# A change to a kernel

A Trainium2 kernel in raw Bass. Each change is traced through the code before it is run; then its result is given, and at the end why.

## The inputs

From the reference program:

~~~python
kernel_name = 'mk_conv_attn_hybrid_d2_conv_nhwc128_8b78d5'
~~~

The reference program's inputs, by name, type and shape:

~~~text
x: float32 [4, 32, 128, 128]
L0_conv_key_w: float32 [1, 16, 16, 9, 2]
L0_conv_key_skip_w: float32 [1, 16]
L0_conv_key_skip_b: float32 [16]
L0_conv_query_w: float32 [1, 16, 16, 9, 2]
L0_conv_query_skip_w: float32 [1, 16]
L0_conv_query_skip_b: float32 [16]
L0_conv_value_w: float32 [1, 16, 16, 9, 2]
L0_conv_value_skip_w: float32 [1, 16]
L0_conv_value_skip_b: float32 [16]
L0_conv_proj_w: float32 [16, 1, 32, 17, 2]
L0_conv_proj_skip_w: float32 [16, 1]
L0_conv_proj_skip_b: float32 [1]
L0_conv_norm1_g: float32 [1]
L0_conv_norm1_b: float32 [1]
L0_conv_attn_norm_g: float32 [1]
L0_conv_attn_norm_b: float32 [1]
L0_conv_norm2_g: float32 [1]
L0_conv_norm2_b: float32 [1]
L0_conv_mixer_w1: float32 [1, 1, 32, 17, 2]
L0_conv_mixer_skip_w1: float32 [1, 1]
L0_conv_mixer_skip_b1: float32 [1]
L0_conv_mixer_norm_g1: float32 [1]
L0_conv_mixer_norm_b1: float32 [1]
L0_conv_mixer_w2: float32 [1, 1, 32, 17, 2]
L0_conv_mixer_skip_w2: float32 [1, 1]
L0_conv_mixer_skip_b2: float32 [1]
L0_conv_mixer_norm_g2: float32 [1]
L0_conv_mixer_norm_b2: float32 [1]
L0_conv_mixer_out_g: float32 [1]
L0_conv_mixer_out_b: float32 [1]
L1_attn_rotation_params: float32 [16384]
L1_attn_entangle_params: float32 [16384]
L1_attn_Wq: float32 [128, 128]
L1_attn_Wk: float32 [128, 128]
L1_attn_Wv: float32 [128, 128]
L1_ffn_router_w: float32 [128, 8]
L1_ffn_router_b: float32 [8]
L1_ffn_expert_w: float32 [8, 128, 128]
L1_ffn_expert_b: float32 [8, 128]
~~~

## The kernel

This version passes the check below. Parts that the changes do not touch are left out, as marked.

~~~python
from contextlib import ExitStack
import numpy as np
# ... lines 3 to 8 stand in the diff
P = 128
NB, NT, NH, NW = 4, 32, 128, 128
NI = NB * NT
HEADS = 16
K33 = 33
FQ = 2 * K33
K17 = 17
FM = 2 * K17
ROWS = 2 * K17
NM = ROWS * K17
# ... lines 19 to 21 left out
GRP = 4
NG = NI // GRP
# ... lines 24 to 26 left out
D = 128
SEQ = NT * NH
KT = SEQ // P
QC = 512
NQC = SEQ // QC
# ... lines 32 to 37 left out
def tables():
# ... lines 39 to 48 left out
    low = np.zeros((ROWS, K17))
# ... lines 50 to 52 left out
    low[0, 0] = 1
# ... lines 54 to 74 left out
class Chain:
    def __init__(self, eng, sem):
        self.eng, self.sem, self.n, self.off = eng, sem, 0, 0
    def step(self, ins):
        ins.then_inc(self.sem, 1)
        self.n += 1
        self.eng.wait_ge(self.sem, self.off + self.n)
    def enter(self, it, per):
        self.before, self.per = self.n, per
# ... lines 84 to 87 left out
        self.off = 0
def reached(eng, sem, value):
    if not (isinstance(value, int) and value <= 0):
        eng.wait_ge(sem, value)
def over(ap, axis, n):
    shape = list(ap.shape)
    return ap.unsqueeze(axis).to_broadcast(shape[:axis] + [n] + shape[axis:])
def semaphores(nc, held, stage, names):
    made = {n: nc.alloc_semaphore(f"{stage}_{n}") for n in names.split()}
    held.extend(made.values())
# ... lines 98 to 105 stand in the diff
    m.keep = keep
    m.ident = keep[:, 0:P]
    m.tie = keep[:, P:].rearrange("p (i j) -> p i j", i=EXPERTS)
    small = sb(ctx, "small", [P, 208])
    m.sc = small[:, 0:len(SCALARS)]
    m.skips = small[:, 32:96]
    m.biases = small[:, 96:144]
    m.col = small[:, 144:176]
    m.gram = small[:, 176:208]
    m.ps = [ctx.enter_context(nc.psum_tensor(f"bank{i}", [P, 512], F32)) for i in range(8)]
    with ExitStack() as l0:
        c0 = where['dft'][0]
        m.tab = sb(l0, "table", [P, where['var'][1] - c0])
        def tab(name, rows=P):
            lo, hi = where[name]
            return m.tab[0:rows, lo - c0:hi - c0]
        m.dft = tab('dft')
        m.dft17 = m.dft.rearrange("p (s k) -> p s k", s=2)[:, :, 0:K17]
        m.rows, m.cols, m.batch, m.low, m.var = tab('rows', FM), tab('cols', FM), tab('batch'), tab('low'), tab('var')
        pair = sb(l0, "pair", [P, 2, 2 * NM])
        m.wraw = pair[0:64, 0, :].rearrange("p (r k c) -> p r k c", r=ROWS, c=2)
        m.weff = pair[0:64, 1, :].rearrange("p (c m) -> p c m", c=2)
        m.feat = pair[:, 0, :].rearrange("p (x y) -> p x y", x=FM)
# ... lines 129 to 140 left out
        m.turned = r[:, :]
# ... lines 142 to 156 left out
    m.mixD = b[:, 2048:2176]
    m.mixT = b[:, 2176:2304]
    m.mixA = b[:, 2304:2432]
    m.score, m.expo, m.prob = (b[:, 10496 + 512 * i:11008 + 512 * i].rearrange("p (h s) -> p h s", h=HEADS)
                               for i in range(3))
    m.dcq = b[0:1, 12804:13316].rearrange("p (h s) -> p h s", h=HEADS)
    m.dck = b[0:1, 13316:15364].rearrange("p (h t) -> p h t", h=HEADS)
    m.wk = b[:, 15364:16384]
    m.zprod = b[:, 0:4096].rearrange("p (s k h t) -> p s k h t", s=2, k=4, h=4)
# ... lines 166 to 181 stand in the diff
        m.lnT = sb(l2, "normed_T", [P, 2, GRP, P])
        m.rw = sb(l2, "router_weights", [P, EXPERTS])
        m.rb = sb(l2, "router_biases", [P, EXPERTS])
        m.eb = sb(l2, "expert_biases", [EXPERTS, D])
        m.gT = sb(l2, "gates_T", [EXPERTS, 2, GRP, P])
        m.pa = sb(l2, "scaled_a", [P, 2, 4, D])
        m.pb = sb(l2, "scaled_b", [P, 2, 4, D])
        m.pc = sb(l2, "scaled_sum", [P, 2, 4, D])
        m.y = sb(l2, "group_result", [P, 2, GRP, D])
# ... lines 191 to 193 left out
        m.fac = sb(l2, "row_factors", [P, 4, NI])
    return m
def stage_tokens(nc, held, m, ins, tok, const):
    s = semaphores(nc, held, "tokens", "tables x weights cleared scalars v sums averaged added rooted stored ready")
    x = ins['x'].rearrange("b t h w -> (b t) h w")
    Q = NH // 4
    nt = m.keep.shape[1]
    with nc.Block() as block:
        @block.sync
        def _(sp):
            for q in range(4):
                sp.dma_start(m.a[:, q * Q:q * Q + Q, :], x[:, q * Q:q * Q + Q, :]).then_inc(s.x, 16)
            sp.wait_ge(s.ready, 1)
            for q in range(4):
                sp.dma_start(tok[:, q * Q:q * Q + Q, :], m.a[:, q * Q:q * Q + Q, :]).then_inc(s.stored, 16)
            sp.wait_ge(s.stored, 64)
        @block.gpsimd
        def _(pool):
            pool.memset(m.wraw, 0.0).then_inc(s.cleared, 1)
            pool.memset(m.mixw, 0.0).then_inc(s.cleared, 1)
            pool.memset(m.turned, 0.0)
        @block.scalar
        def _(act):
# ... lines 217 to 219 left out
            with nc.allow_non_contiguous_dma(reason="skip weights and biases, a few numbers"):
                for i, n in enumerate(SCALARS):
                    src = ins[n]
                    if len(src.shape) == 2:
                        src = src.rearrange("a b -> (a b)")
                    act.dma_start(m.sc[:, i:i + 1], src.partition_broadcast(P)).then_inc(s.scalars, 16)
                for i, n in enumerate(['query', 'key', 'value', 'proj']):
                    w = ins[f'L0_conv_{n}_skip_w'].rearrange("a b -> (a b)")
                    act.dma_start(m.skips[:, 16 * i:16 * i + 16], w.partition_broadcast(P)).then_inc(s.scalars, 16)
                    if n == 'proj':
                        w = ins['L0_conv_proj_w'][:, 0]
                        act.dma_start(m.wraw[48:64, 0:16], w[:, 0:16]).then_inc(s.weights, 16)
                        act.dma_start(m.wraw[48:64, K17 + 1:ROWS], w[:, 31:15:-1]).then_inc(s.weights, 16)
# ... lines 233 to 236 left out
                    act.dma_start(m.wraw[16 * i:16 * i + 16, 0:8, 0:9], w[:, 0:8]).then_inc(s.weights, 16)
                    act.dma_start(m.wraw[16 * i:16 * i + 16, K17 + 1:K17 + 9, 0:9], w[:, 15:7:-1])\
                        .then_inc(s.weights, 16)
                load_mixer(act, m, ins, 1, s.weights)
            act.wait_ge(s.added, 1)
            act.activation(m.spare[:, 320:352], m.spare[:, 320:352], ACT.Sqrt).then_inc(s.rooted, 1)
            act.wait_ge(s.added, 2)
            act.activation(m.col[:, 4:5], m.col[:, 3:4], ACT.Sqrt).then_inc(s.rooted, 1)
            act.wait_ge(s.tables, 32)
            act.wait_ge(s.weights, 16 * 10)
            act.wait_ge(s.scalars, 16 * (len(SCALARS) + 7))
        @block.tensor
        def _(pe):
            pe.wait_ge(s.tables, 32)
            pe.wait_ge(s.sums, 1)
            pe.matmul(m.ps[0][:, 0:32], m.batch, m.spare[:, 192:224], start=True, stop=True).then_inc(s.averaged, 1)
            pe.wait_ge(s.sums, 2)
            pe.matmul(m.ps[1][:, 0:32], m.batch, m.spare[:, 352:384], start=True, stop=True).then_inc(s.averaged, 1)
        @block.vector
        def _(vec):
# ... lines 257 to 260 left out
            sq = m.spare[:, 448:512].rearrange("p (g k) -> p g k", g=32)
# ... lines 262 to 277 left out
            vec.tensor_scalar(rstd, m.ps[1][:, 0:32], EPS, None, ALU.add).then_inc(s.added, 1)
            vec.wait_ge(s.rooted, 1)
# ... lines 280 to 291 left out
            vec.tensor_scalar(m.col[:, 3:4], m.col[:, 3:4], EPS, None, ALU.add).then_inc(s.added, 1)
            vec.wait_ge(s.rooted, 2)
# ... lines 294 to 298 left out
def load_mixer(eng, m, ins, i, sem):
    w = ins[f'L0_conv_mixer_w{i}'][0, 0]
    eng.dma_start(m.mixw[:, 0:16], w[0:16].partition_broadcast(P)).then_inc(sem, 16)
    eng.dma_start(m.mixw[:, K17 + 1:ROWS], w[31:15:-1].partition_broadcast(P)).then_inc(sem, 16)
def stage_forward(nc, held, m, tok):
    s = semaphores(nc, held, "forward", "in0 in1 in2 in3 first copied second scaled v")
# ... lines 305 to 308 left out
    with nc.Block() as block:
        @block.sync
        def _(sp):
            def body(it):
                for u in range(UN):
                    g = it * UN + u
                    reached(sp, s.first, g - UN + 1)
                    sp.dma_start(m.load[:, u], tok_img[:, bass.ds(g * GRP, GRP), :]).then_inc(arrived[u], 16)
            body(0)
            with sp.Fori(1, NG // UN) as it:
                body(it)
# ... lines 320 to 341 left out
        def _(act):
            with act.Fori(0, NG // UN) as it:
                for u in range(UN):
                    g = it * UN + u
                    act.wait_ge(s.first, g + 1)
                    act.copy(m.half33[:, bass.ds(g * GRP, GRP), :],
                             m.ps[u % 2][:, 0:GRP * FQ].rearrange("p (t x) -> p t x", t=GRP)).then_inc(s.copied, 1)
        @block.vector
        def _(vec):
            c = Chain(vec, s.v)
            for r in range(rounds):
                vec.wait_ge(s.second, r + 1)
                vec.tensor_scalar(m.ft[:, r * per:r * per + per, :].rearrange("p x y -> p (x y)"),
                                  m.ps[4 + r % 4][:, 0:per * FQ], m.col[:, 0:1], None, ALU.mult)\
                    .then_inc(s.scaled, 1)
            vec.wait_ge(s.scaled, rounds)
            c.step(vec.tensor_scalar(m.ft[:, 0, 0:1], m.ft[:, 0, 0:1], m.col[:, 1:2], None, ALU.add))
# ... lines 359 to 365 left out
    c.step(vec.scalar_tensor_tensor(out=im[:, 0:K17], in0=sc, scalar=-1.0, in1=cs, op0=ALU.mult, op1=ALU.subtract))
def stage_modes(nc, held, m):
    s = semaphores(nc, held, "modes", "v modes weights high turned copied gram")
    R2 = 2.0 ** 0.5
    wt = m.weff.rearrange("p c (r k) -> p c r k", r=ROWS)
# ... lines 371 to 458 left out
def stage_weights(nc, held, m):
    s = semaphores(nc, held, "weights", "v")
    w = weight_views(m)
    with nc.Block() as block:
        @block.vector
        def _(vec):
# ... lines 465 to 471 left out
            low = over(m.low, 2, HEADS)
# ... lines 473 to 516 left out
def stage_scores(nc, held, m):
    s = semaphores(nc, held, "scores", "v a p0 p1 p2 p3 used done sub exp cleared probs turned copied mixed mixc")
# ... lines 519 to 521 left out
    with nc.Block() as block:
        def operands(k, j):
            a, part = left[j]
# ... lines 525 to 573 left out
        def _(act):
            for k in range(LOWT):
                if k:
                    act.wait_ge(s.used, 4 * (k - 1) + 4)
                a, part = left[3]
# ... lines 579 to 611 left out
def stage_mix(nc, held, m, mix):
# ... lines 613 to 617 left out
    with nc.Block() as block:
# ... lines 619 to 649 left out
        def _(act):
            for k, (m0, n) in enumerate(MT):
                act.wait_ge(s.turned, k + 1)
                src = m.ps[k % 3][:, 0:2 * P].rearrange("p (c n) -> p c n", c=2)[:, :, 0:n]
                act.copy(m.modes[:, :, m0:m0 + n], src).then_inc(s.copied, 1)
            copy_coefficients(act, m, s, len(MT))
        @block.sync
        def _(sp):
            sp.wait_ge(s.added, NCH)
            for q in range(4):
                sp.dma_start(mix[:, 32 * q:32 * q + 32, :], m.a[:, 32 * q:32 * q + 32, :]).then_inc(s.stored, 16)
            sp.wait_ge(s.stored, 64)
        @block.vector
        def _(vec):
# ... lines 664 to 670 left out
            for i, (k, q) in enumerate(steps):
# ... lines 672 to 674 left out
                for j, (part, u) in enumerate([(0, w.ur), (1, w.ui), (0, w.ui), (1, w.ur)]):
                    src = m.ps[2 * (i % 3) + part][0:n, :].rearrange("p (h t) -> p h t", h=4)
                    ins = vec.tensor_tensor(m.zprod[0:n, i % 2, j], src, over(u[0:n, k, 4 * q:4 * q + 4], 2, P), ALU.mult)
# ... lines 678 to 707 left out
    return vec.scalar_tensor_tensor(out=g[:, 0, :, 1], in0=ip, scalar=-1.0, in1=im_, op0=ALU.mult, op1=ALU.subtract)
# ... lines 709 to 734 left out
def banked(m, bank):
    return m.ps[bank][:, :].rearrange("p (t w) -> p t w", t=GRP)
def stage_inverse(nc, held, m, kind, mix=None, ins=None):
# ... lines 738 to 858 left out
    sc1, bi1, sc2, bi2, sa, sb = (m.aff[:, i, :] for i in range(6))
# ... lines 860 to 863 left out
        def _(pe):
            pe.wait_ge(s.ones, 1)
            for i, src in enumerate([total, t]):
                pe.wait_ge(s.sums, i + 1)
                pe.matmul(m.ps[i][:, 0:P], ones, src, start=True, stop=True).then_inc(s.summed, 1)
        @block.scalar
        def _(act):
            for i, (dst, src) in enumerate([(root, var), (root2, t)][:2 if kind == 'proj' else 1]):
                act.wait_ge(s.added, i + 1)
                act.activation(dst, src if i else root, ACT.Sqrt).then_inc(s.rooted, 1)
# ... lines 874 to 906 left out
def stage_attended(nc, held, m):
    s = semaphores(nc, held, "attended", "normed staged first copied")
    with nc.Block() as block:
        @block.vector
        def _(vec):
            def step(t, u):
# ... lines 913 to 919 left out
                if live(g):
                    vec.wait_ge(s.first, g + 1)
                    vec.tensor_copy(m.half17[:, bass.ds(g * GRP, GRP), :],
                                    m.ps[u % 2][:, 0:GRP * FM].rearrange("p (t x) -> p t x", t=GRP))\
                        .then_inc(s.copied, 1)
            sweep(vec, step, 2)
        @block.scalar
        def _(act):
            def step(t, u):
                act.wait_ge(s.normed, t + 1)
                reached(act, s.first, t - 1)
                for j in range(GRP):
                    img = bass.ds(t * GRP + j, 1)
                    e = act.activation(m.ust[:, u % 2, j, :], m.b[:, img, :].rearrange("p a w -> p (a w)"), ACT.Identity,
                                       scale=m.aff[:, 2, img], bias=m.aff[:, 3, img])
                e.then_inc(s.staged, 1)
            sweep(act, step, 0)
        @block.tensor
        def _(pe):
            def step(t, u):
                pe.wait_ge(s.staged, t + 1)
                reached(pe, s.copied, t - 1)
                for j in range(GRP):
                    mm = pe.matmul(m.ps[u % 2][:, j * FM:j * FM + FM], m.ust[:, u % 2, j, :], m.dft17,
                                   start=True, stop=True)
                mm.then_inc(s.first, 1)
            sweep(pe, step, 0)
def stage_mixer(nc, held, m, i):
    s = semaphores(nc, held, f"mixer{i}", "v second added rooted coef turned copied")
# ... lines 949 to 953 left out
    var, root, fac, con = (m.col[:, 16 + j:17 + j] for j in range(4))
    with nc.Block() as block:
        @block.tensor
        def _(pe):
            for r, (lo, hi) in enumerate(rounds):
                for xf in range(lo, hi):
                    mm = pe.matmul(m.ps[r][:, (xf - lo) * FM:(xf - lo) * FM + FM], m.half17[:, :, xf], m.dft17,
                                   start=True, stop=True)
                mm.then_inc(s.second, 1)
            turn_coefficients(pe, m, s, 0)
        @block.scalar
        def _(act):
            act.wait_ge(s.added, 1)
            act.activation(root, var, ACT.Sqrt).then_inc(s.rooted, 1)
            copy_coefficients(act, m, s, 0)
        @block.vector
        def _(vec):
# ... lines 971 to 989 left out
            vec.tensor_scalar(var, var, EPS, None, ALU.add).then_inc(s.added, 1)
            vec.wait_ge(s.rooted, 1)
# ... lines 992 to 996 left out
def stage_residual(nc, held, m, ins):
    s = semaphores(nc, held, "residual", "in0 in1 in2 in3 normed partly whole")
# ... lines 999 to 1001 left out
    with nc.Block() as block:
        @block.sync
        def _(sp):
            def body(it):
                for u in range(UN):
                    g = it * UN + u
                    reached(sp, s.whole, g - UN + 1)
                    sp.dma_start(load[:, u], x_img[:, bass.ds(g * GRP, GRP), :]).then_inc(arrived[u], 16)
# ... lines 1010 to 1013 left out
        def _(act):
            def step(t, u):
                for j in range(GRP):
                    img = bass.ds(t * GRP + j, 1)
                    a = m.a[:, img, :].rearrange("p a w -> p (a w)")
                    e = act.activation(a, a, ACT.Identity, scale=m.aff[:, 0, img], bias=m.aff[:, 1, img])
                e.then_inc(s.normed, 1)
            sweep(act, step, 0)
        @block.gpsimd
        def _(pool):
            def body(it):
                for u in range(UN):
                    g = it * UN + u
                    pool.wait_ge(arrived[u], (it + 1) * 16)
                    pool.tensor_tensor(group(m.b, g), group(m.b, g), load[:, u], ALU.add).then_inc(s.partly, 1)
            with pool.Fori(0, NG // UN) as it:
                body(it)
        @block.vector
        def _(vec):
            def step(t, u):
                if live(t):
                    reached(vec, s.whole, t)
                    vec.wait_ge(s.normed, t + 1)
# ... lines 1037 to 1039 left out
                if live(g):
                    if isinstance(g, int) and g == NG - 1:
                        vec.wait_ge(s.whole, NG)
                    for j in range(GRP):
                        img = bass.ds(g * GRP + j, 1)
                        vec.bn_stats(m.stat[:, img, :], m.b[:, img, :])
            sweep(vec, step, 1)
def row_factors(vec, c, st, fac, factor, rooted):
    mean, dev, t, q = (fac[:, i, :] for i in range(4))
    vec.tensor_tensor(t, st[:, :, 1], st[:, :, 4], ALU.add)
    c.step(vec.tensor_tensor(dev, st[:, :, 1], st[:, :, 4], ALU.subtract))
    vec.tensor_scalar(mean, t, 0.5, None, ALU.mult)
    c.step(vec.tensor_scalar(dev, dev, 0.5, None, ALU.mult))
    c.step(vec.tensor_tensor(dev, dev, dev, ALU.mult))
    c.step(vec.tensor_tensor(q, st[:, :, 2], st[:, :, 5], ALU.add))
    c.step(vec.scalar_tensor_tensor(out=dev, in0=q, scalar=1.0 / D, in1=dev, op0=ALU.mult, op1=ALU.add))
    vec.tensor_scalar(dev, dev, EPS, None, ALU.add).then_inc(factor, 1)
# ... lines 1057 to 1068 stand in the diff
            for i, n in enumerate(names):
                src = ins[n]
                if len(src.shape) == 1:
                    src = src.rearrange("(d e) -> d e", d=D)
                sp.dma_start(raw[:, i, :], src).then_inc(s.loaded, 16)
# ... lines 1074 to 1079 stand in the diff
            pe.wait_ge(s.mapsc, 1)
            for i in (0, 1):
                mm = pe.matmul(m.ps[6][:, i * D:i * D + D], rawT[:, i, :], rawT[:, 2 + i, :], start=True, stop=True)
            mm.then_inc(s.maps, 1)
            def step(t, u):
                pe.wait_ge(s.staged, t + 1)
                reached(pe, s.copied, t - 1)
                for j in range(GRP):
                    mm = pe.transpose(m.ps[u % 2][:, j * P:j * P + P], ln[:, u % 2, j, :], m.ident)
                mm.then_inc(s.turnedr, 1)
            sweep(pe, step, 0)
        @block.scalar
        def _(act):
            act.wait_ge(s.factor, 1)
            act.activation(fac[:, 1], fac[:, 1], ACT.Sqrt).then_inc(s.rooted, 1)
            def step(t, u):
                act.wait_ge(s.turnedr, t + 1)
                act.copy(group(m.a, t), banked(m, u % 2)).then_inc(s.copied, 1)
            sweep(act, step, 0)
        @block.vector
        def _(vec):
            c = Chain(vec, s.v)
# ... lines 1102 to 1107 stand in the diff
            vec.wait_ge(s.maps, 1)
            vec.wait_ge(s.mapsc, 1)
            vec.tensor_copy(m.maps[:, 0:2, :].rearrange("p k d -> p (k d)"), m.ps[6][:, 0:2 * D])
            vec.tensor_copy(m.maps[:, 2, :], rawT[:, 4, :])
            def step(t, u):
                reached(vec, s.turnedr, t - 1)
                for j in range(GRP):
                    img = t * GRP + j
                    e = vec.tensor_scalar(ln[:, u % 2, j, :], m.b[:, bass.ds(img, 1), :], fac[:, 0, bass.ds(img, 1)],
                                          fac[:, 1, bass.ds(img, 1)], ALU.subtract, ALU.mult)
                e.then_inc(s.staged, 1)
# ... lines 1119 to 1266 stand in the diff
    out_img = out.rearrange("b t h w -> h (b t) w")
    ONE = 1
    stored = [s.stored0, s.stored1]
    with nc.Block() as block:
        @block.sync
        def _(sp):
            with nc.allow_non_contiguous_dma(reason="weights of the experts, once"):
                sp.dma_start(m.w8[:, :].rearrange("p (e c) -> p e c", e=EXPERTS),
                             ins['L1_ffn_expert_w'].rearrange("e d c -> d e c")).then_inc(s.loaded, 16)
                sp.dma_start(m.rw[:, :], ins['L1_ffn_router_w']).then_inc(s.loaded, 16)
                sp.dma_start(m.rb[:, :], ins['L1_ffn_router_b'].partition_broadcast(P)).then_inc(s.loaded, 16)
                sp.dma_start(m.eb[:, :], ins['L1_ffn_expert_b']).then_inc(s.loaded, 16)
            with sp.Fori(0, NG // 2) as it:
                for u in (0, 1):
                    g = it * 2 + u
                    sp.wait_ge(s.result, g + 1)
                    sp.dma_start(out_img[:, bass.ds(g * GRP, GRP), :], m.y[:, u]).then_inc(stored[u], 16)
# ... lines 1284 to 1286 left out
        def _(pe):
            pe.wait_ge(s.loaded, 64)
            def experts(g, u, tiles):
                for j in tiles:
# ... lines 1291 to 1296 left out
                    mm.then_inc(s.tiles, 1)
            def step(t, u):
                if live(t):
                    pe.wait_ge(s.normed, t + 1)
# ... lines 1301 to 1303 left out
                    mm.then_inc(s.turned, 1)
# ... lines 1305 to 1312 left out
                if live(t):
                    pe.wait_ge(s.copied, t + 1)
# ... lines 1315 to 1329 left out
        def _(act):
            act.wait_ge(s.factor, 1)
            act.activation(m.fac[:, 1], m.fac[:, 1], ACT.Sqrt).then_inc(s.rooted, 1)
            def scale(g, u, tiles):
                for j in tiles:
                    n = g * GRP + j
                    act.wait_ge(s.tiles, n + 1)
# ... lines 1337 to 1341 left out
            def step(t, u):
                if live(t):
                    act.wait_ge(s.turned, t + 1)
                    reached(act, s.tiles, (t - 1) * GRP)
                    act.copy(m.lnT[:, u % 2], banked(m, 0)).then_inc(s.copied, 1)
# ... lines 1347 to 1349 left out
                if live(t):
                    act.wait_ge(s.shifted, t + 1)
                    act.activation(m.gt[:, u % 2, 1], m.gt[:, u % 2, 1], ACT.Exp).then_inc(s.exp, 1)
# ... lines 1353 to 1360 left out
        def _(pool):
            with pool.Fori(0, NI // 2) as it:
                for u in (0, 1):
                    n = it * 2 + u
                    pool.wait_ge(s.scaled_a, n + 1)
                    pool.wait_ge(s.scaled_b, n + 1)
                    pool.wait_ge(s.reduced, ONE + it * 2)
                    pool.tensor_tensor(m.pc[:, u], m.pa[:, u], m.pb[:, u], ALU.add).then_inc(s.scaled_sum, 1)
        @block.vector
        def _(vec):
            c = Chain(vec, s.v)
            vec.sem_inc(s.reduced, ONE)
            vec.wait_ge(s.loaded, 64)
            row_factors(vec, c, m.st, m.fac, s.factor, s.rooted)
            def normed(t, u):
# ... lines 1376 to 1380 left out
                e.then_inc(s.normed, 1)
            def weigh(g, u, tiles, before):
                for j in tiles:
                    n = g * GRP + j
                    vec.wait_ge(s.tiles, n + 1)
                    reached(vec, s.scaled_sum, n - 1)
                    src = m.ps[4 + 2 * (j % 2)][:, :].rearrange("p (e c) -> p e c", e=4)
# ... lines 1388 to 1449 left out
        held = []
# ... lines 1451 to 1482 left out
def kernel(**inputs):
# ... lines 1484 to 1487 left out
    for name in NAMES:
        a = np.ascontiguousarray(inputs[name])
        arrays[f"in_{name}"] = a
        ins[name] = nc.dram_tensor(f"in_{name}", a.shape, mybir.dt.from_np(a.dtype), kind="ExternalInput").ap()
# ... lines 1492 to 1498 left out
~~~

## The check

Each version is built for the chip and then run in the instruction-level simulator with its race detector on. The run must end, and the outputs must be finite and agree with the reference within bounds. A version can fail by a data race, a semaphore race, a deadlock, NaN or inf, wrong values, a read of memory that it has not written, or a refusal by the build. The simulator fills memory that was never written with NaN and refuses most reads of bytes that still belong to an earlier tile.

## Change 1, to the kernel above

~~~diff
--- before.py
+++ after.py
@@ -3,6 +3,8 @@
 import concourse.bass as bass
 from concourse import mybir
 F32 = mybir.dt.float32
+F32R = mybir.dt.float32r
+F16 = mybir.dt.float16
 ALU = mybir.AluOpType
 ACT = mybir.ActivationFunctionType
 AX = mybir.AxisListType
@@ -98,8 +100,8 @@
     return Names(made)
 def memory(nc, ctx, where):
     m = Views()
-    def sb(scope, name, shape):
-        return scope.enter_context(nc.sbuf_tensor(name, shape, F32))
+    def sb(scope, name, shape, dtype=F32):
+        return scope.enter_context(nc.sbuf_tensor(name, shape, dtype))
     m.a = sb(ctx, "images_a", [P, NI, NW])
     m.b = sb(ctx, "images_b", [P, NI, NW])
     keep = sb(ctx, "keep", [P, where['tie'][1]])
@@ -166,16 +168,23 @@
     m.zsum = b[:, 4096:8192].rearrange("p (c h t) -> p c h t", c=2, h=HEADS)
     m.st = sb(ctx, "row_stats", [P, NI, 6])
     with ExitStack() as l1:
-        m.kT = sb(l1, "keys_T", [P, SEQ])
-        m.qT = sb(l1, "queries_T", [P, SEQ])
-        m.q2 = sb(l1, "query_norms", [P, SEQ])
-        m.v = sb(l1, "values", [P, KT, D + 1])
+        m.scratch = sb(l1, "normed_scratch", [P, 3072])
+    with ExitStack() as l1:
+        m.kH = sb(l1, "keys_high", [P, SEQ], F32R)
+        m.kL = sb(l1, "keys_low", [P, SEQ], F32R)
+        m.v = sb(l1, "values", [P, KT, 2 * D + 2], F16)
+        m.qH = sb(l1, "queries_high", [P, 2, QC], F32R)
+        m.qL = sb(l1, "queries_low", [P, 2, QC], F32R)
+        m.q2 = sb(l1, "query_norms", [P, 2, QC])
         m.dist = sb(l1, "distances", [P, 2, QC])
-        m.prb = sb(l1, "weights", [P, 2, QC])
+        m.wt = sb(l1, "weights", [P, 2, QC])
+        m.wH = sb(l1, "weights_high", [P, 2, QC], F16)
+        m.wL = sb(l1, "weights_low", [P, 2, QC], F16)
         m.maps = sb(l1, "maps", [P, 3, D])
+        m.unit = sb(l1, "value_units", [P, D])
+        m.halves = sb(l1, "halves", [P, P])
         m.k2 = sb(l1, "key_norms", [P, KT])
         m.rden = sb(l1, "reciprocals", [P, 8])
-        m.halves = sb(l1, "halves", [P, P])
     with ExitStack() as l2:
         m.ln = sb(l2, "normed", [P, 2, GRP, D])
         m.w8 = sb(l2, "expert_weights", [P, EXPERTS * D])
@@ -1057,12 +1066,13 @@
     vec.wait_ge(rooted, 1)
     c.step(vec.reciprocal(dev, dev))
 def stage_normed(nc, held, m, ins):
-    s = semaphores(nc, held, "normed", "v loaded turned mapsc maps done rooted factor staged turnedr copied")
+    s = semaphores(nc, held, "normed", "v loaded turned mapsc maps done rooted factor staged turnedr copied scaled units")
     names = ['L1_attn_rotation_params', 'L1_attn_entangle_params', 'L1_attn_Wq', 'L1_attn_Wk', 'L1_attn_Wv']
-    raw = m.kT[:, 0:640].rearrange("p (k d) -> p k d", k=5)
-    rawT = m.kT[:, 640:1280].rearrange("p (k d) -> p k d", k=5)
-    fac = m.kT[:, 1280:1280 + 4 * NI].rearrange("p (k t) -> p k t", k=4)
-    ln = m.qT[:, 0:1024].rearrange("p (s t w) -> p s t w", s=2, t=GRP)
+    raw = m.scratch[:, 0:640].rearrange("p (k d) -> p k d", k=5)
+    rawT = m.scratch[:, 640:1280].rearrange("p (k d) -> p k d", k=5)
+    fac = m.scratch[:, 1280:1280 + 4 * NI].rearrange("p (k t) -> p k t", k=4)
+    ln = m.scratch[:, 1792:2816].rearrange("p (s t w) -> p s t w", s=2, t=GRP)
+    diag, unit = m.scratch[:, 2816:2944], m.scratch[:, 2944:2948]
     with nc.Block() as block:
         @block.sync
         def _(sp):
@@ -1074,6 +1084,8 @@
         @block.tensor
         def _(pe):
             pe.wait_ge(s.loaded, 80)
+            pe.wait_ge(s.scaled, 1)
+            pe.matmul(m.ps[7][:, 0:D], m.halves[:, :], diag, start=True, stop=True).then_inc(s.units, 1)
             for i in range(5):
                 mm = pe.transpose(m.ps[4 + i // 4][:, (i % 4) * D:(i % 4) * D + D], raw[:, i, :], m.ident)
             mm.then_inc(s.turned, 1)
@@ -1102,6 +1114,17 @@
             row_factors(vec, c, m.stat, fac, s.factor, s.rooted)
             vec.memset(m.halves[:, :], 0.5)
             vec.memset(m.v[:, :, D:D + 1], 1.0)
+            vec.wait_ge(s.loaded, 80)
+            vec.tensor_reduce(unit[:, 0:1], raw[:, 4, :], AX.X, ALU.max)
+            c.step(vec.tensor_reduce(unit[:, 1:2], raw[:, 4, :], AX.X, ALU.min))
+            c.step(vec.scalar_tensor_tensor(out=unit[:, 2:3], in0=unit[:, 1:2], scalar=-1.0, in1=unit[:, 0:1],
+                                            op0=ALU.mult, op1=ALU.max))
+            c.step(vec.tensor_scalar(unit[:, 2:3], unit[:, 2:3], 1e-30, None, ALU.max))
+            c.step(vec.reciprocal(unit[:, 3:4], unit[:, 2:3]))
+            vec.tensor_scalar(diag, m.ident, unit[:, 2:3], None, ALU.mult)
+            vec.tensor_scalar(raw[:, 4, :], raw[:, 4, :], unit[:, 3:4], None, ALU.mult).then_inc(s.scaled, 1)
+            vec.wait_ge(s.units, 1)
+            vec.tensor_scalar(m.unit[:, :], m.ps[7][:, 0:D], 2.0, None, ALU.mult)
             vec.wait_ge(s.turned, 1)
             vec.tensor_copy(rawT[:, 0:4, :].rearrange("p k d -> p (k d)"), m.ps[4][:, :])
             vec.tensor_copy(rawT[:, 4, :], m.ps[5][:, 0:D]).then_inc(s.mapsc, 1)
@@ -1119,148 +1142,256 @@
             sweep(vec, step, 0)
 LEAD = 3
 def stage_attention(nc, held, m):
-    s = semaphores(nc, held, "attn", "proj_k proj_q proj_v k_copied k_squared q_copied q_squared v_copied q_norm k_norm "
-                   "q_norm_copied k_norm_copied turned v_stored scores dist inner outer summed recip added")
+    s = semaphores(nc, held, "attn", "proj_k proj_v k_high k_low k_squared k_norm k_norm_copied v_copied turned v_high "
+                   "v_low proj_q q_high q_low q_squared q_norm q_norm_copied scores dist inner outer high low "
+                   "summed_high summed_low recip moved merged scaled added")
     a = m.a[:, :, :].rearrange("p a b -> p (a b)")
-    vst, sq = m.dist[:, 0, :], m.prb
     NC = SEQ // 512
-    ONE = 1
+    START = 2
     TILES = NQC * KT
     with nc.Block() as block:
         @block.tensor
         def _(pe):
-            for sem in (s.k_norm, s.q_norm, s.turned, s.summed):
-                pe.sem_inc(sem, ONE)
+            for sem in (s.summed_high, s.summed_low):
+                pe.sem_inc(sem, START)
+            def project_queries(c, finished):
+                pe.wait_ge(s.added, START + finished)
+                pe.wait_ge(s.q_norm_copied, START + c)
+                pe.matmul(m.ps[3][:, :], m.maps[:, 0, :], a[:, bass.ds(c * QC, QC)], start=True, stop=True)\
+                    .then_inc(s.proj_q, 1)
+            def query_norms(c, slot):
+                pe.wait_ge(s.q_squared, c + 1)
+                pe.wait_ge(s.q_low, c + 1)
+                pe.matmul(m.ps[3][:, :], m.halves[:, :], m.q2[:, slot, :], start=True, stop=True).then_inc(s.q_norm, 1)
+            def norm_and_turn(b, ch):
+                n = b * NC + ch
+                pe.wait_ge(s.k_squared, n + 1)
+                for j in range(4):
+                    mm = pe.matmul(m.ps[6][:, ch * 4 + j:ch * 4 + j + 1], m.wt[:, ch % 2, j * P:j * P + P],
+                                   m.halves[:, 0:1], start=True, stop=True)
+                mm.then_inc(s.k_norm, 1)
+                if ch >= 2:
+                    pe.wait_ge(s.v_low, n - 1)
+                pe.wait_ge(s.v_copied, n + 1)
+                for j in range(4):
+                    mm = pe.transpose(m.ps[7 if ch % 2 else 2][:, j * P:j * P + P], m.dist[:, ch % 2, j * P:j * P + P],
+                                      m.ident)
+                mm.then_inc(s.turned, 1)
             with pe.Fori(0, NB) as b:
-                pe.wait_ge(s.dist, ONE + b * TILES)
-                pe.wait_ge(s.added, ONE + b * (NQC * 4))
+                pe.wait_ge(s.dist, START + b * TILES)
+                pe.wait_ge(s.merged, START + b * (NQC * 4))
+                project_queries(b * NQC, b * NQC)
                 for ch in range(NC):
                     n = b * NC + ch
                     src = a[:, bass.ds(n * 512, 512)]
-                    pe.wait_ge(s.k_copied, ONE + n)
-                    pe.matmul(m.ps[0][:, :], m.maps[:, 1, :], src, start=True, stop=True).then_inc(s.proj_k, 1)
-                    pe.wait_ge(s.q_copied, ONE + n)
-                    pe.wait_ge(s.q_squared, ONE + n)
-                    pe.matmul(m.ps[1][:, :], m.maps[:, 0, :], src, start=True, stop=True).then_inc(s.proj_q, 1)
-                    pe.wait_ge(s.v_copied, ONE + n)
-                    pe.matmul(m.ps[2][:, :], m.maps[:, 2, :], src, start=True, stop=True).then_inc(s.proj_v, 1)
-                    pe.wait_ge(s.q_norm_copied, ONE + n)
-                    pe.wait_ge(s.q_squared, ONE + n + 1)
-                    pe.matmul(m.ps[3][:, :], m.halves[:, :], sq[:, 1, :], start=True, stop=True).then_inc(s.q_norm, 1)
-                    pe.wait_ge(s.k_norm_copied, ONE + n)
-                    pe.wait_ge(s.k_squared, ONE + n + 1)
-                    for j in range(4):
-                        mm = pe.matmul(m.ps[4][:, j:j + 1], sq[:, 0, j * P:j * P + P], m.halves[:, 0:1],
-                                       start=True, stop=True)
-                    mm.then_inc(s.k_norm, 1)
-                    pe.wait_ge(s.v_stored, ONE + n)
-                    pe.wait_ge(s.v_copied, ONE + n + 1)
-                    for j in range(4):
-                        mm = pe.transpose(m.ps[5][:, j * P:j * P + P], vst[:, j * P:j * P + P], m.ident)
-                    mm.then_inc(s.turned, 1)
-                for sem in (s.k_copied, s.q_copied, s.q_squared, s.v_stored, s.q_norm_copied, s.k_norm_copied):
-                    pe.wait_ge(sem, ONE + (b + 1) * NC)
-                def run(qc, first, last):
-                    n0 = (b * NQC + qc) * KT
+                    if ch >= 2:
+                        pe.wait_ge(s.k_low, n - 1)
+                        pe.wait_ge(s.k_squared, n - 1)
+                    pe.matmul(m.ps[ch % 2][:, :], m.maps[:, 1, :], src, start=True, stop=True).then_inc(s.proj_k, 1)
+                    if ch >= 2:
+                        pe.wait_ge(s.v_copied, n - 1)
+                    pe.matmul(m.ps[4 + ch % 2][:, :], m.maps[:, 2, :], src, start=True, stop=True).then_inc(s.proj_v, 1)
+                    if ch == 0:
+                        query_norms(b * NQC, 0)
+                    else:
+                        norm_and_turn(b, ch - 1)
+                norm_and_turn(b, NC - 1)
+                for sem in (s.k_low, s.k_squared, s.v_low, s.v_copied):
+                    pe.wait_ge(sem, (b + 1) * NC)
+                pe.wait_ge(s.k_norm_copied, b + 1)
+                def run(qc, slot, first, last):
+                    c = b * NQC + qc
+                    n0 = c * KT
                     def scores(k):
-                        if not first or k >= 4:
-                            pe.wait_ge(s.dist, ONE + n0 + k - 3)
-                        q = bass.ds((qc + k // KT) * QC, QC)
-                        pe.matmul(m.ps[k % 4][:, :], m.kT[:, k % KT * P:k % KT * P + P], m.qT[:, q],
-                                  start=True, stop=True).then_inc(s.scores, 1)
+                        tile, q = k % KT, (slot + k // KT) % 2
+                        if k == KT:
+                            pe.wait_ge(s.q_low, c + 2)
+                        if not first or k >= LEAD:
+                            pe.wait_ge(s.dist, START + n0 + k + 1 - (2 if tile < 2 else 3))
+                        for i, (key, query) in enumerate(((m.kH, m.qH), (m.kL, m.qH), (m.kH, m.qL))):
+                            mm = pe.matmul(m.ps[tile % 3][:, :], key[:, tile * P:tile * P + P], query[:, q, :],
+                                           start=(i == 0), stop=(i == 2))
+                        mm.then_inc(s.scores, 1)
+                    def sum_low(k):
+                        pe.wait_ge(s.low, START + n0 + k + 1)
+                        for j in range(4):
+                            mm = pe.matmul(m.ps[4 + j][:, 0:D + 1], m.wL[:, k % 2, j * P:j * P + P],
+                                           m.v[:, k, 0:D + 1], start=False, stop=(k == KT - 1))
+                        mm.then_inc(s.summed_low, 1)
                     if first:
                         for k in range(LEAD):
                             scores(k)
                     for k in range(KT):
                         if k + LEAD < (KT if last else KT + LEAD):
                             scores(k + LEAD)
-                        pe.wait_ge(s.outer, ONE + n0 + k + 1)
-                        if k == 0 and not first:
-                            pe.wait_ge(s.added, ONE + (b * NQC + qc) * 4)
+                        if k == 8 and not last:
+                            project_queries(c + 1, c)
+                        if k == 16 and not last:
+                            query_norms(c + 1, 1 - slot)
+                        pe.wait_ge(s.high, START + n0 + k + 1)
                         for j in range(4):
-                            mm = pe.matmul(m.ps[4 + j][:, 0:D + 1], m.prb[:, k % 2, j * P:j * P + P], m.v[:, k, :],
-                                           start=(k == 0), stop=(k == KT - 1))
-                        mm.then_inc(s.summed, 1)
-                run(0, True, False)
-                with pe.Fori(1, NQC - 1) as qc:
-                    run(qc, False, False)
-                run(NQC - 1, False, True)
+                            if k == 0 and not first:
+                                pe.wait_ge(s.merged, START + (c - 1) * 4 + j + 1)
+                            mm = pe.matmul(m.ps[4 + j][:, 0:2 * D + 1], m.wH[:, k % 2, j * P:j * P + P],
+                                           m.v[:, k, 0:2 * D + 1], start=(k == 0), stop=(k == KT - 1))
+                        mm.then_inc(s.summed_high, 1)
+                        if k > 0:
+                            sum_low(k - 1)
+                    sum_low(KT - 1)
+                run(0, 0, True, False)
+                with pe.Fori(0, NQC // 2 - 1) as pair:
+                    for i in (1, 2):
+                        run(pair * 2 + i, i % 2, False, False)
+                run(NQC - 1, 1, False, True)
         @block.vector
         def _(vec):
-            for sem in (s.q_copied, s.q_norm_copied, s.k_norm_copied, s.v_stored, s.dist, s.added):
-                vec.sem_inc(sem, ONE)
+            for sem in (s.q_norm_copied, s.dist, s.high, s.merged, s.added):
+                vec.sem_inc(sem, START)
+            def split_queries(c, slot):
+                vec.wait_ge(s.proj_q, c + 1)
+                vec.tensor_copy(m.qH[:, slot, :], m.ps[3][:, :]).then_inc(s.q_high, 1)
+                vec.wait_ge(s.q_high, c + 1)
+                vec.tensor_tensor(m.qL[:, slot, :], m.ps[3][:, :], m.qH[:, slot, :], ALU.subtract).then_inc(s.q_low, 1)
             with vec.Fori(0, NB) as b:
-                for ch in range(NC):
+                split_queries(b * NQC, 0)
+                for ch in range(NC + 1):
                     n = b * NC + ch
-                    vec.wait_ge(s.proj_q, n + 1)
-                    vec.tensor_copy(m.qT[:, ch * 512:ch * 512 + 512], m.ps[1][:, :]).then_inc(s.q_copied, 1)
-                    vec.wait_ge(s.q_norm, ONE + n + 1)
-                    vec.tensor_copy(m.q2[:, ch * 512:ch * 512 + 512], m.ps[3][:, :]).then_inc(s.q_norm_copied, 1)
-                    vec.wait_ge(s.k_norm, ONE + n + 1)
-                    vec.tensor_copy(m.k2[:, 4 * ch:4 * ch + 4], m.ps[4][:, 0:4]).then_inc(s.k_norm_copied, 1)
-                    vec.wait_ge(s.turned, ONE + n + 1)
-                    vec.tensor_copy(m.v[:, 4 * ch:4 * ch + 4, 0:D], m.ps[5][:, :].rearrange("p (j d) -> p j d", j=4))\
-                        .then_inc(s.v_stored, 1)
-                vec.wait_ge(s.q_norm_copied, ONE + (b + 1) * NC)
-                vec.wait_ge(s.k_norm_copied, ONE + (b + 1) * NC)
-                def distances(qc, k, first):
-                    n0 = (b * NQC + qc) * KT
-                    vec.wait_ge(s.scores, n0 + k + 1)
-                    vec.wait_ge(s.outer, ONE + (n0 + k - 1 if k >= 2 or not first else n0))
-                    vec.scalar_tensor_tensor(out=m.dist[:, k % 2, :], in0=m.ps[k % 4][:, :], scalar=m.k2[:, k:k + 1],
-                                             in1=m.q2[:, bass.ds(qc * QC, QC)], op0=ALU.subtract,
-                                             op1=ALU.subtract).then_inc(s.dist, 1)
+                    part = slice(ch * 512, ch * 512 + 512)
+                    if ch < NC:
+                        vec.wait_ge(s.proj_k, n + 1)
+                        vec.tensor_copy(m.kH[:, part], m.ps[ch % 2][:, :]).then_inc(s.k_high, 1)
+                    if ch > 0:
+                        tiles = slice(4 * ch - 4, 4 * ch)
+                        vec.wait_ge(s.v_high, n)
+                        vec.tensor_tensor(m.v[:, tiles, D + 1:2 * D + 1],
+                                          m.ps[2 if ch % 2 else 7][:, :].rearrange("p (j d) -> p j d", j=4),
+                                          m.v[:, tiles, 0:D], ALU.subtract).then_inc(s.v_low, 1)
+                    if ch < NC:
+                        vec.wait_ge(s.k_high, n + 1)
+                        vec.tensor_tensor(m.kL[:, part], m.ps[ch % 2][:, :], m.kH[:, part], ALU.subtract)\
+                            .then_inc(s.k_low, 1)
+                vec.wait_ge(s.k_norm, (b + 1) * NC)
+                vec.tensor_copy(m.k2[:, :], m.ps[6][:, 0:KT]).then_inc(s.k_norm_copied, 1)
+                vec.wait_ge(s.k_norm_copied, b + 1)
+                def distances(qc, slot, k):
+                    c = b * NQC + qc + k // KT
+                    t, slot = (b * NQC + qc) * KT + k, (slot + k // KT) % 2
+                    if k % KT == 0:
+                        vec.wait_ge(s.q_norm_copied, START + c + 1)
+                    vec.wait_ge(s.scores, t + 1)
+                    vec.wait_ge(s.outer, START + t - 1)
+                    vec.scalar_tensor_tensor(out=m.dist[:, k % 2, :], in0=m.ps[k % KT % 3][:, :],
+                                             scalar=m.k2[:, k % KT:k % KT + 1], in1=m.q2[:, slot, :],
+                                             op0=ALU.subtract, op1=ALU.subtract).then_inc(s.dist, 1)
+                def high_part(qc, k):
+                    t = (b * NQC + qc) * KT + k
+                    vec.wait_ge(s.outer, START + t + 1)
+                    vec.wait_ge(s.summed_high, START + t - 1)
+                    vec.wait_ge(s.low, START + t - 1)
+                    vec.tensor_copy(m.wH[:, k % 2, :], m.wt[:, k % 2, :]).then_inc(s.high, 1)
                 def finish(qc):
                     c = b * NQC + qc
-                    rows = [bass.ds(b * KT + qc * 4 + j, 1) for j in range(4)]
-                    vec.wait_ge(s.summed, ONE + c * KT + KT)
+                    def low(j):
+                        return a[:, bass.ds(c * QC + j * D, D)]
+                    vec.wait_ge(s.summed_high, START + (c + 1) * KT)
+                    vec.wait_ge(s.summed_low, START + (c + 1) * KT)
                     for j in range(4):
-                        e = vec.reciprocal(m.rden[:, j:j + 1], m.ps[4 + j][:, D:D + 1])
-                    e.then_inc(s.recip, 1)
-                    vec.wait_ge(s.recip, c + 1)
+                        vec.reciprocal(m.rden[:, j:j + 1], m.ps[4 + j][:, D:D + 1])
+                        e = vec.tensor_copy(low(j), m.ps[4 + j][:, D + 1:2 * D + 1])
+                        e.then_inc(s.moved, 1)
                     for j in range(4):
-                        x = m.b[:, rows[j], :].rearrange("p a d -> p (a d)")
-                        vec.scalar_tensor_tensor(out=x, in0=m.ps[4 + j][:, 0:D], scalar=m.rden[:, j:j + 1], in1=x,
-                                                 op0=ALU.mult, op1=ALU.add).then_inc(s.added, 1)
-                    vec.wait_ge(s.added, ONE + c * 4 + 4)
+                        part = m.ps[3][:, j * D:j * D + D]
+                        vec.wait_ge(s.moved, c * 4 + j + 1)
+                        vec.tensor_tensor(part, m.ps[4 + j][:, 0:D], low(j), ALU.add).then_inc(s.merged, 1)
+                    for j in range(4):
+                        part = m.ps[3][:, j * D:j * D + D]
+                        vec.wait_ge(s.merged, START + c * 4 + j + 1)
+                        e = vec.scalar_tensor_tensor(out=part, in0=part, scalar=m.rden[:, j:j + 1], in1=m.unit[:, :],
+                                                     op0=ALU.mult, op1=ALU.mult)
+                    e.then_inc(s.scaled, 1)
+                    vec.wait_ge(s.scaled, c + 1)
+                    x = m.b[:, bass.ds(c * 4, 4), :]
+                    vec.tensor_tensor(x, banked(m, 3), x, ALU.add).then_inc(s.added, 1)
+                    vec.wait_ge(s.added, START + c + 1)
                     vec.tensor_copy(m.rden[:, 4:8], m.rden[:, 0:4])
                     for j in range(4):
-                        vec.bn_stats(m.st[:, rows[j], :], m.b[:, rows[j], :])
-                def run(qc, first):
+                        row = bass.ds(c * 4 + j, 1)
+                        vec.bn_stats(m.st[:, row, :], m.b[:, row, :])
+                def run(qc, slot, first, last):
                     for k in range(KT):
-                        distances(qc, k, first)
-                        if k == 1 and not first:
+                        if k + 1 < KT or not last:
+                            distances(qc, slot, k + 1)
+                        high_part(qc, k)
+                        if k == 0 and not first:
                             finish(qc - 1)
-                run(0, True)
-                with vec.Fori(1, NQC) as qc:
-                    run(qc, False)
+                        if k == 10 and not last:
+                            split_queries(b * NQC + qc + 1, 1 - slot)
+                distances(0, 0, 0)
+                run(0, 0, True, False)
+                with vec.Fori(0, NQC // 2 - 1) as pair:
+                    for i in (1, 2):
+                        run(pair * 2 + i, i % 2, False, False)
+                run(NQC - 1, 1, False, True)
                 finish(NQC - 1)
         @block.scalar
         def _(act):
-            for sem in (s.k_copied, s.k_squared, s.q_squared, s.v_copied, s.outer):
-                act.sem_inc(sem, ONE)
+            act.sem_inc(s.outer, START)
+            def square_queries(c, slot):
+                act.wait_ge(s.proj_q, c + 1)
+                act.wait_ge(s.q_low, c + 1)
+                act.activation(m.q2[:, slot, :], m.ps[3][:, :], ACT.Square).then_inc(s.q_squared, 1)
+            def copy_norms(c, slot):
+                act.wait_ge(s.q_norm, c + 1)
+                act.copy(m.q2[:, slot, :], m.ps[3][:, :]).then_inc(s.q_norm_copied, 1)
             with act.Fori(0, NB) as b:
-                for ch in range(NC):
+                act.wait_ge(s.low, START + b * TILES)
+                act.wait_ge(s.summed_high, START + b * TILES)
+                act.wait_ge(s.summed_low, START + b * TILES)
+                square_queries(b * NQC, 0)
+                for ch in range(NC + 1):
                     n = b * NC + ch
-                    act.wait_ge(s.proj_k, n + 1)
-                    act.wait_ge(s.k_norm, ONE + n)
-                    act.activation(sq[:, 0, :], m.ps[0][:, :], ACT.Square).then_inc(s.k_squared, 1)
-                    act.copy(m.kT[:, ch * 512:ch * 512 + 512], m.ps[0][:, :]).then_inc(s.k_copied, 1)
-                    act.wait_ge(s.q_copied, ONE + n + 1)
-                    act.wait_ge(s.q_norm, ONE + n)
-                    act.activation(sq[:, 1, :], m.ps[1][:, :], ACT.Square).then_inc(s.q_squared, 1)
-                    act.wait_ge(s.proj_v, n + 1)
-                    act.wait_ge(s.turned, ONE + n)
-                    act.copy(vst, m.ps[2][:, :]).then_inc(s.v_copied, 1)
-                act.wait_ge(s.k_norm, ONE + (b + 1) * NC)
-                with act.Fori(0, NQC) as qc:
+                    if ch < NC:
+                        act.wait_ge(s.proj_k, n + 1)
+                        if ch >= 2:
+                            act.wait_ge(s.k_norm, n - 1)
+                        act.activation(m.wt[:, ch % 2, :], m.ps[ch % 2][:, :], ACT.Square).then_inc(s.k_squared, 1)
+                        act.wait_ge(s.proj_v, n + 1)
+                        if ch >= 2:
+                            act.wait_ge(s.turned, n - 1)
+                        act.copy(m.dist[:, ch % 2, :], m.ps[4 + ch % 2][:, :]).then_inc(s.v_copied, 1)
+                    if ch == 0:
+                        copy_norms(b * NQC, 0)
+                    else:
+                        act.wait_ge(s.turned, n)
+                        act.copy(m.v[:, 4 * ch - 4:4 * ch, 0:D],
+                                 m.ps[2 if ch % 2 else 7][:, :].rearrange("p (j d) -> p j d", j=4)).then_inc(s.v_high, 1)
+                act.wait_ge(s.k_norm, (b + 1) * NC)
+                def run(qc, slot, last):
                     n0 = (b * NQC + qc) * KT
                     for k in range(KT):
-                        act.wait_ge(s.dist, ONE + n0 + k + 1)
+                        act.wait_ge(s.dist, START + n0 + k + 1)
                         act.activation(m.dist[:, k % 2, :], m.dist[:, k % 2, :], ACT.Exp, scale=2.0).then_inc(s.inner, 1)
+                        act.wait_ge(s.low, START + n0 + k - 1)
                         act.wait_ge(s.inner, n0 + k + 1)
-                        act.wait_ge(s.summed, ONE + (n0 + k - 1 if k >= 2 else n0))
-                        act.activation(m.prb[:, k % 2, :], m.dist[:, k % 2, :], ACT.Exp).then_inc(s.outer, 1)
+                        act.activation(m.wt[:, k % 2, :], m.dist[:, k % 2, :], ACT.Exp).then_inc(s.outer, 1)
+                        if k == 10 and not last:
+                            square_queries(b * NQC + qc + 1, 1 - slot)
+                        if k == 18 and not last:
+                            copy_norms(b * NQC + qc + 1, 1 - slot)
+                run(0, 0, False)
+                with act.Fori(0, NQC // 2 - 1) as pair:
+                    for i in (1, 2):
+                        run(pair * 2 + i, i % 2, False)
+                run(NQC - 1, 1, True)
+        @block.gpsimd
+        def _(pool):
+            pool.sem_inc(s.low, START)
+            with pool.Fori(0, NB * NQC) as c:
+                for k in range(KT):
+                    pool.wait_ge(s.high, START + c * KT + k + 1)
+                    pool.wait_ge(s.summed_low, START + c * KT + k - 1)
+                    pool.tensor_tensor(m.wL[:, k % 2, :], m.wt[:, k % 2, :], m.wH[:, k % 2, :], ALU.subtract)\
+                        .then_inc(s.low, 1)
 def stage_experts(nc, held, m, ins, out):
     s = semaphores(nc, held, "experts", "loaded v factor rooted normed turned copied logits shifted exp gates gates_turned "
                    "gates_copied biased tiles scaled_a scaled_b scaled_sum reduced partly result stored0 stored1")
~~~

### Trace

1. The diff, hunk by hunk.
- Hunk 1: names `F32R` and `F16`.
- Hunk 2: `sb` takes a dtype.
- Hunk 3: new `m.scratch` scope. The attention scope now holds `kH, kL, qH, qL` (F32R), `v, wH, wL` (F16), `q2, dist, wt` (two slots), `unit`, `halves`.
- Hunk 4: `stage_normed` views move to `scratch`; new `diag`, `unit`, semaphores `scaled`, `units`.
- Hunk 5: PE waits `scaled`, matmul into bank 7.
- Hunk 6: vector scales `raw[:, 4, :]`, writes `diag` and `m.unit`.
- Hunk 7: `stage_attention` is rewritten with high and low parts, START = 2, banks 0 to 7, and a new GpSimd block.

2. Space per partition. `a` and `b` take 131072 bytes. The old attention scope was 3×16384 + 16512 + 4096 + 4096 + 1536 + 128 + 32 + 512 = 76064. The new one is 32768 + 16512 (32×258×2) + 5×4096 + 2×2048 + 1536 + 512 + 512 + 128 + 32 = 76576. Growth is 512 bytes. The width of `keep` is left out, so the total cannot be formed.

3. Does `scratch` alias something that `stage_normed` writes? Its scope closes before the next opens. If the space is reused, its 12288 bytes lie over `kH` (16384 bytes). `stage_normed` writes `m.halves`, `m.v`, `m.maps` and `m.unit`, all declared after `kH`. The views end at column 2948 of 3072. No overlap with those four.

4. Order in `stage_normed`. PE waits `loaded` 80 and `scaled` 1, then reads `halves`, `diag` and `raw`. The vector writes `halves` before several `c.step` waits. `diag` is written just ahead of the instruction that increments `scaled`. The Trainium skill, "PSUM — Partial Sum Buffer", gives the VectorE queue as strict FIFO. The two reduces feed through `c.step`. The vector waits `units`, then `turned`, and PE produces both after `scaled`. No cycle.

5. Columns of `v`. Column 128 is set by `vec.memset(m.v[:, :, D:D + 1], 1.0)`. Columns 0:128 come from the ACT copy and 129:257 from the vector subtract. Matmuls read 0:257 and 0:129. Column 257 is never read. Every byte read has a writer.

6. Operand legality. `wL` is computed on GpSimd from SBUF only. `finish` has at most one PSUM tensor input per instruction, and PSUM writes are fp32. The matmuls pair F32R with F32R, F16 with F16, F32 with F32. The vector writes F32R tiles and reads `kH` back as an input. Whether the builder accepts that, or fp16 accumulation, the Trainium skill does not say. This stays open.

7. Projection phase, banks 0 and 1. PE issues `pe.matmul(m.ps[ch % 2][:, :], m.maps[:, 1, :], src, ...).then_inc(s.proj_k, 1)`. For b = 0, ch = 0, n = 0 there are two readers of bank 0.
- Vector: `vec.wait_ge(s.proj_k, n + 1)`, then `vec.tensor_copy(m.kH[:, part], m.ps[ch % 2][:, :])`, and after `k_high` the subtract into `kL`, again from bank 0.
- ACT: `act.wait_ge(s.proj_k, n + 1)`, then `act.activation(m.wt[:, ch % 2, :], m.ps[ch % 2][:, :], ACT.Square)`.

Is one reader ordered behind the other? ACT's waits in this loop are `proj_k`, `k_norm`, `proj_v`, `turned`, `q_norm`. It never waits on `k_high` or `k_low`. The vector's waits are `proj_k`, `v_high`, `k_high`. It never waits on `k_squared`.

8. Indirect order at ch = 0. ACT first runs `square_queries`, which waits `q_low` 1. The vector increments `q_low` in `split_queries`, ahead of its bank 0 copy. So `q_low` releases both engines at the same point. The vector goes on to bank 0 at once, and ACT reaches bank 0 after one Square on bank 3. The vector's two reads and ACT's read are unordered.

9. A middle trip, ch = 3, n = 3, bank 1. ACT waits `proj_k` 4 and `k_norm` 2. `k_norm` 2 follows `k_squared` 2 on PE, and PE's waits before it cover at most `k_low` 1 (chunk 0), not the vector's reads of chunk 3. The vector waits `proj_k` 4, then `v_high` 3 before the `v` subtract. ACT increments `v_high` 3 in its own ch = 3 trip, after the Square of bank 1. So the `kL` read is ordered behind ACT's Square. The `kH` copy comes before that wait and is not. The last trip that reads a key bank, ch = 7, has the same shape. The Trainium skill, "PSUM — Partial Sum Buffer", states that a ScalarE read and a VectorE read of one bank and quadrant at once raise the collision error, reads against reads included. The old code had ACT alone on bank 0, and on bank 1 it held ACT back with `act.wait_ge(s.q_copied, ONE + n + 1)`. The new code has no such line for the key banks. This is a bank conflict on every chunk.

10. Other shared banks. Bank 3: ACT's Square waits `q_low`, and `query_norms` waits `q_squared` and `q_low`; ordered. Banks 2 and 7: the vector reads after `v_high` n, and PE rewrites after `v_low` n−1; ordered. Bank 6: PE writes all 32 columns, the vector reads after `k_norm` 8. Banks 4 and 5: rewritten after `v_copied` n−1.

11. Score banks. Tile 31 uses bank 1, the next tiles 0 and 1 use banks 0 and 1. For k = 33 the wait is `dist` ≥ START + n0 + 32, so tile 31 has been read. For k = 32, `dist` ≥ START + n0 + 31 covers tile 30, bank 0. For k = 3 on the first run, START + 1 covers tile 0. These hold.

12. Progress in the main loop. At k = 30 PE needs distances(31), which needs `outer` of tile 29 and the vector's `high_part(29)` needs `summed_high` of tile 27, already issued. At k = 0 of the next chunk, PE waits `merged` from `finish`, which needs `summed_low` of all 32 tiles, issued earlier, and `scores(35)`-type waits need only distances(0). `high_part(0)` precedes `finish` and needs `summed_high` two tiles back. No deadlock shows.

13. Bank 3 in `finish`. The vector writes it at k = 0 of chunk c+1. ACT's `copy_norms(c+1)` read it earlier, and `distances` waits `q_norm_copied` START + c + 2 first. The next `project_queries` waits `added` START + c + 1. `low(j)` overwrites the part of `a` for chunk c, whose projections are complete through `proj_q` and `proj_k`. The first `reciprocal` is followed by the copy that increments `moved`. This closes.

14. Values. `halves` times `diag` gives 0.5·unit per column, doubled into `m.unit`. The scale on row d of `Wv` is undone on output column d, if `maps[:, 2, :]` is the transpose as written. Weights exp(exp(·)) lie between 1 and e, within fp16 range.

15. Weighing. The one fault traced is the unordered pair of reads of bank `ch % 2` by ScalarE and VectorE after `proj_k`, first met at b = 0, ch = 0 on bank 0. No line orders them on any schedule. A refusal by the build over F32R operands or space would come earlier but is not shown by the printed lines. The forecast is a PSUM bank conflict reported as a data race.

Verdict before the run: it fails with a data race (chance of passing: 22 in 100).

### Result

The version failed with a data race.

~~~text
PsumBankConflict: PSUM bank conflict (core 0): Activation READ(bank0) and the earlier DVE READ(bank0) both use PSUM bank 0, partitions 0-31, and nothing orders them: the earlier instruction is DVE instruction #1390 and engine Activation is only synchronized with DVE instructions through #1389.
Prior Instruction I-8730 : DVE TensorCopy wait:S[attn_proj_k]>=R[DVE_tmp_8723] out=[dt.float32r@keys_high_set:[[4096, 128], [1, 512]]] in=[dt.float32@bank0_set:[[512, 128], [1, 512]]]  update:S[attn_k_high]++1
Current Instruction I-10546 : ACT Activation wait:S[attn_proj_k]>=R[Activation_tmp_10540] out=[dt.float32@weights_set:[[1024, 128], [1, 512]]] in=[dt.float32@bank0_set:[[512, 128], [1, 512]], 0, 1, 0] func=ActivationFunctionType.Square  update:S[attn_k_squared]++1
  Fil
~~~

## Trying a fix

Steps 7 to 9 found this: the DVE `TensorCopy` of `bank0` into `keys_high` (#1390) and ACT's `Square` both wait only on `attn_proj_k`. Waiting for `k_squared` before the copy orders both vector reads; making ACT wait for `k_low` before its Square, where the Square now stands, would deadlock through `v_high`.

~~~diff
--- before.py
+++ after.py
@@ -1260,4 +1260,5 @@
                     if ch < NC:
                         vec.wait_ge(s.proj_k, n + 1)
+                        vec.wait_ge(s.k_squared, n + 1)
                         vec.tensor_copy(m.kH[:, part], m.ps[ch % 2][:, :]).then_inc(s.k_high, 1)
                     if ch > 0:
~~~

Both vector reads of bank `ch % 2` now follow ACT's Square of the same chunk. That Square needs `proj_k`, and from chunk 2 `k_norm` of two chunks back, so it never waits on this chunk's vector work and no cycle arises. The count `n + 1` also holds across batches, since only ACT increments `k_squared`. The other shared banks look ordered; numerical bounds and an unseen fault in the main loop remain as risks. Chance of passing: 77 in 100.

The patched version stopped with an error in the simulator.

~~~text
RuntimeError: I-7067: start=False matmul into bank4 outside an open accumulation group in that PSUM bank (none started, already stopped, or the data belongs to another group): missing start=True?
~~~

### A second try, on top of the first

The bank 0 conflict no longer shows; the run now stops at a fault it hid. The message names a `start=False` matmul into bank 4 and leaves open which of its three cases applies. In `run`, the high product of tile `KT - 1` closes the group with `stop=(k == KT - 1)`. Only afterwards do `sum_low(k - 1)`, here tile 30, and `sum_low(KT - 1)` add to the same bank, both with `start=False`; bank 4 is `j == 0`, the first of them. The rewrite, which put the low sums one tile behind, set this off. The closing matmul has to be the last one in each bank and, as a caution, should cover all columns read. Both last low sums move ahead of the last high product.

~~~diff
--- before.py
+++ after.py
@@ -1217,5 +1217,5 @@
                         for j in range(4):
                             mm = pe.matmul(m.ps[4 + j][:, 0:D + 1], m.wL[:, k % 2, j * P:j * P + P],
-                                           m.v[:, k, 0:D + 1], start=False, stop=(k == KT - 1))
+                                           m.v[:, k, 0:D + 1], start=False, stop=False)
                         mm.then_inc(s.summed_low, 1)
                     if first:
@@ -1230,4 +1230,7 @@
                             query_norms(c + 1, 1 - slot)
                         pe.wait_ge(s.high, START + n0 + k + 1)
+                        if k == KT - 1:
+                            sum_low(k - 1)
+                            sum_low(k)
                         for j in range(4):
                             if k == 0 and not first:
@@ -1236,7 +1239,6 @@
                                            m.v[:, k, 0:2 * D + 1], start=(k == 0), stop=(k == KT - 1))
                         mm.then_inc(s.summed_high, 1)
-                        if k > 0:
+                        if 0 < k < KT - 1:
                             sum_low(k - 1)
-                    sum_low(KT - 1)
                 run(0, 0, True, False)
                 with pe.Fori(0, NQC // 2 - 1) as pair:
~~~

Every low sum now falls inside the group, which the full-width high product of tile 31 closes. `sum_low(31)` waits for `low` of tile 31, which needs `high` of tile 31 and `summed_low` of tile 29, issued at `k == 30`; no cycle arises. Each tile is still summed once, so both counts stay at 32 per chunk, and `finish` waits for both. Narrow additions to a wider open group and the final numerical comparison remain the risks. Chance of passing: 77 in 100.

The patched version passed the check.

The run confirms that the patched version passes in the simulator; it was not run on a chip. The new wait cures the bank conflict. The second patch meets a demand of the check and mends no fault of a chip, and it orders more than a chip needs: TensorE now holds tile 31's high product back until `low` of tile 31. Neither "has to be the last one in each bank" nor "should cover all columns read" is a rule of the chip: there `stop` has no observable effect. No hunk of the second patch was run alone.

## Why change 1 failed

The rule is the one step 9 cites from the PSUM page: two engines on one bank and quadrant collide, reads included. A chip is harmed where the reads overlap in time. Before the change `act.wait_ge(s.q_copied, ONE + n + 1)` guarded bank 1.

The check also wants each `start=False` matmul that is issued with `start` and `stop` alone, as here, inside an open group. On the chip the written-bits, which `stop` leaves alone, decide whether it adds, so the late low sums would still have accumulated.

The trace in hindsight. Steps 7 and 8 decided the first fault, and step 9 supplied the rule. Step 8 is wrong that `q_low` releases both engines: only ACT waits on it there, and the vector's copy of bank 0 waits on `proj_k` alone; the finding stands. The trace missed the second: no step compared `stop=(k == KT - 1)` on the high product with the low sums issued after it.

Step 12 has one false name, "`scores(35)`-type waits". The bound `k + LEAD < KT + LEAD` ends at `scores(34)`.

The runs settle the doubts of steps 2 and 6, since the build accepted the space and the F32R and F16 operands, and the patched version's values passed.

To carry over. When a change lets a second engine use the same bank and quadrant of PSUM, check that waits, direct or through another engine, order the two engines' accesses, reads included; that both wait on the matmul that filled the bank does not order them against each other. Check that the added wait does not stand ahead of an increment that the other engine needs first. When a second series of matmuls joins an accumulation group, and all of them are issued with `start` and `stop` alone, as here, this check also needs the matmul marked `stop` to be the last one issued into it.
